# A change to a kernel

A Trainium2 kernel in raw Bass. Each change is traced through the code before it is run; then its result is given, and at the end why.

## The inputs

The reference program's inputs, by name, type and shape:

~~~text
x: float32 [8, 256, 256]
ctx_768: float32 [8, 120, 192]
L0_xattn_W_proj: float32 [192, 256]
L0_xattn_b_proj: float32 [256]
L0_xattn_g_state: float32 [256]
L0_xattn_beta_state: float32 [256]
L0_xattn_g_input: float32 [256]
L0_xattn_beta_input: float32 [256]
L0_xattn_g_out: float32 [256]
L0_xattn_beta_out: float32 [256]
L0_xattn_W_u: float32 [512, 256]
L0_xattn_b_u: float32 [256]
L0_xattn_W_r: float32 [512, 256]
L0_xattn_b_r: float32 [256]
L0_xattn_W_n: float32 [512, 256]
L0_xattn_b_n: float32 [256]
L1_xattn_ln1_g: float32 [256]
L1_xattn_ln1_b: float32 [256]
L1_xattn_a1_Wq: float32 [256, 1024]
L1_xattn_a1_Wk: float32 [256, 1024]
L1_xattn_a1_Wv: float32 [256, 1024]
L1_xattn_a1_Wo: float32 [1024, 256]
L1_xattn_a1_bo: float32 [256]
L1_xattn_ln2_g: float32 [256]
L1_xattn_ln2_b: float32 [256]
L1_xattn_a2_Wq: float32 [256, 1024]
L1_xattn_a2_Wk: float32 [192, 1024]
L1_xattn_a2_Wv: float32 [192, 1024]
L1_xattn_a2_Wo: float32 [1024, 256]
L1_xattn_a2_bo: float32 [256]
L1_xattn_ln3_g: float32 [256]
L1_xattn_ln3_b: float32 [256]
L1_xattn_ff_Wp: float32 [256, 2048]
L1_xattn_ff_bp: float32 [2048]
L1_xattn_ff_Wo: float32 [1024, 256]
L1_xattn_ff_bo: float32 [256]
~~~

## The kernel

This version passes the check below. Parts that the changes do not touch are left out, as marked.

~~~python
from collections import namedtuple
from contextlib import ExitStack
import concourse.bass as bass
from concourse import mybir
F32 = mybir.dt.float32
F32R = mybir.dt.float32r
ALU = mybir.AluOpType
ACT = mybir.ActivationFunctionType
AX = mybir.AxisListType
B, S, D = 8, 256, 256
SC, DC = 120, 192
HEADS, DH = 16, 64
PAIRS = HEADS // 2
FF = 1024
KT = D // 128
NT = S // 128
EPS = 1e-5
L0B = 2
# ... lines 19 to 24 stand in the diff
         "L1_xattn_ln1_g", "L1_xattn_ln1_b", "L1_xattn_ln2_g", "L1_xattn_ln2_b",
         "L1_xattn_ln3_g", "L1_xattn_ln3_b"]
NPC = KT * len(PCOLS) + 2 * FF // 128
ROWS = ["L0_xattn_b_proj", "L0_xattn_g_out", "L0_xattn_beta_out", "L1_xattn_a1_bo", "L1_xattn_a2_bo", "L1_xattn_ff_bo"]
WSETS = [["L0_xattn_W_proj", "L0_xattn_W_r", "L0_xattn_W_u", "L0_xattn_W_n"],
# ... lines 30 to 32 left out
KTILES = {"L0_xattn_W_proj": 2, "L0_xattn_W_r": 4, "L0_xattn_W_u": 4, "L0_xattn_W_n": 4,
# ... lines 34 to 36 left out
NCOL = {w: D if w.startswith("L0") or w.endswith("Wo") else 2 * FF if w.endswith("Wp") else HEADS * DH for w in KTILES}
WIDTH = {w: KTILES[w] * NCOL[w] for w in KTILES}
WCHUNKS = [-(-sum(WIDTH[w] for w in ws) // CH) for ws in WSETS]
HALF = CH // 2
AT = {"L0_xattn_W_proj": 0, "L0_xattn_W_r": 512, "L0_xattn_W_u": 1536, "L0_xattn_W_n": 2560,
# ... lines 42 to 57 stand in the diff
       columns(A2W + "q", 1), columns(A2W + "v", 1), whole(2, 6, 2048), whole(2, 7, 3072)] \
    + [whole(3, c, 4096 + c * CH) for c in range(4)] + [whole(3, 4, 0), whole(3, 5, 1024)]
Phase = namedtuple("Phase", "n cols gamma beta bias wo")
A1 = Phase(1, S, "L1_xattn_ln1_g", "L1_xattn_ln1_b", "L1_xattn_a1_bo", "L1_xattn_a1_Wo")
A2 = Phase(2, SC, "L1_xattn_ln2_g", "L1_xattn_ln2_b", "L1_xattn_a2_bo", "L1_xattn_a2_Wo")
FFN = Phase(3, 0, "L1_xattn_ln3_g", "L1_xattn_ln3_b", "L1_xattn_ff_bo", "L1_xattn_ff_Wo")
STEPS = 2 * B * PAIRS
# ... lines 65 to 80 left out
def build(nc, x, ctx_p, weights, params, rows, ident_in, x1_dram, x2_dram, x3_dram, out):
    es = ExitStack()
    with es:
        def sb(name, shape, dt=F32, where=es):
            return where.enter_context(nc.sbuf_tensor(name, shape, dt))
        def sem(name):
# ... lines 87 to 93 stand in the diff
        neg_half = sb("neg_half", [128, L0T])
        ve = sb("var_eps", [128, L0T])
        ve2 = sb("var_eps2", [128, L0T])
        negm = sb("neg_mean", [128, L0T])
# ... lines 98 to 116 left out
        with ExitStack() as l0:
            rb0 = sb("l0_rows_bc", [128, 3, D], where=l0)
            negmx = sb("l0_neg_mean_x", [128, L0T], where=l0)
            nmrx = sb("l0_neg_mean_rstd_x", [128, L0T], where=l0)
            x0 = sb("l0_x", [128, 2, L0T, D], where=l0)
            c0 = sb("l0_ctx", [SC, 2, L0B, D], where=l0)
            xTf = sb("l0_xT", [128, 2, KT, L0T * 128], where=l0)
# ... lines 124 to 130 stand in the diff
            tkh = sb("l0_tok_hi", [SC, L0B, D], F32R, where=l0)
            tkl = sb("l0_tok_lo", [SC, L0B, D], F32R, where=l0)
            nm0 = sb("l0_negmax", [128, L0T], where=l0)
            nms0 = sb("l0_negmax_scaled", [128, L0T], where=l0)
            sum0 = sb("l0_sum", [128, L0T], where=l0)
            e2 = sb("l0_eps_sum2", [128, L0T], where=l0)
            p0 = sb("l0_p", [128, L0T, SC], where=l0)
            pTh0 = sb("l0_pT_hi", [SC, L0T * 128], F32R, where=l0)
            pTl0 = sb("l0_pT_lo", [SC, L0T * 128], F32R, where=l0)
            rt = sb("l0_rhat", [128, L0T, D], where=l0)
            xh0 = sb("l0_xhat", [128, L0T, D], where=l0)
            psf = sb("l0_psT", [128, KT, L0T * 128], where=l0)
            psh = sb("l0_psT_hi", [128, KT, L0T * 128], F32R, where=l0)
            psl = sb("l0_psT_lo", [128, KT, L0T * 128], F32R, where=l0)
            inf = sb("l0_inT", [128, KT, L0T * 128], where=l0)
            inh = sb("l0_inT_hi", [128, KT, L0T * 128], F32R, where=l0)
            inl = sb("l0_inT_lo", [128, KT, L0T * 128], F32R, where=l0)
            tr = sb("l0_tanh_r", [128, KT, L0T * 128], where=l0)
            rph = sb("l0_rps_hi", [128, KT, L0T * 128], F32R, where=l0)
            rpl = sb("l0_rps_lo", [128, KT, L0T * 128], F32R, where=l0)
            tu = sb("l0_tanh_u", [128, KT, L0T * 128], where=l0)
            keep = sb("l0_keep", [128, KT, L0T * 128], where=l0)
            cand = sb("l0_cand", [128, KT, L0T * 128], where=l0)
            x1o = sb("l0_out", [128, L0T, D], where=l0)
        with ExitStack() as l1:
            xin = sb("x_in", [128, NT, D], where=l1)
            xhat = sb("xhat", [128, NT, D], where=l1)
            hf = xhat
            xb = sb("x_plus_bias", [128, 2, NT, D], where=l1)
            hh = sb("hT_hi", [128, 2, KT, S], F32R, where=l1)
            hl = sb("hT_lo", [128, 2, KT, S], F32R, where=l1)
            xo = sb("x_out", [128, NT, D], where=l1)
            with ExitStack() as att:
                qkh = sb("qkT_hi", [128, PAIRS, 2, S], F32R, where=att)
                qkl = sb("qkT_lo", [128, PAIRS, 2, S], F32R, where=att)
                vv = sb("v_hi_lo", [128, NT, HEADS * VW], F32R, where=att)
                p = sb("p", [128, 2, 2, NT * S], where=att)
                pTh = sb("pT_hi", [128, 2, 2, NT * S], F32R, where=att)
                pTl = sb("pT_lo", [128, 2, 2, NT * S], F32R, where=att)
                negmax = sb("negmax", [128, 2, NT, 2], where=att)
                expsum = sb("expsum", [128, 2, NT, 2], where=att)
                rs = sb("rsum", [128, 2, NT * 2], where=att)
                rT = sb("rsumT", [128, 2, S], where=att)
                ob = sb("oT_low_values", [128, S], where=att)
                of = sb("oT", [128, 2, S], where=att)
                on = sb("oT_scaled", [128, S], where=att)
                oh = sb("oT_hi", [128, PAIRS, S], F32R, where=att)
# ... lines 178 to 184 stand in the diff
            fu = p[:, 0, 1, :].rearrange("p (a n) -> p a n", a=2)
            fh = qkh[:, :, 0, :]
            fl = qkl[:, :, 0, :]
        bank = [es.enter_context(nc.psum_tensor(f"bank{i}", [128, 512], F32)) for i in range(8)]
# ... lines 189 to 193 left out
        staged = [sem(f"weights_staged{i}") for i in range(STAGES)]
        w_hi_ready = sem("w_hi_ready")
        w_ready = sem("w_ready")
        z = {n: sem("l0_" + n) for n in (
            "x_in0", "x_in1", "c_in0", "c_in1", "rows_in", "xT", "cT", "xT_full", "xT_hi", "xT_split", "cT_hi", "cT_split", "stats",
            "rstd", "xhat", "tokT", "tok", "tokT_hi", "tokT_split", "tok_full", "tok_hi", "tok_split", "scores",
            "negmax", "exp", "pT", "pT_hi", "pT_split", "routed", "rstats", "rrstd", "rhat", "psT", "ps_full",
            "ps_hi", "ps_split", "inT", "in_full", "in_hi", "in_split", "gate_r", "tanh_r", "rps", "rps_hi",
            "rps_split", "gate_u", "tanh_u", "kept", "gate_n", "cand", "new_step", "new", "new_tok", "ostats", "orstd",
            "ohat", "scaled", "out", "stored")}
# ... lines 204 to 210 stand in the diff
        def wcols(name, kt, lo_col, n):
            a = AT[name] + kt * NCOL[name] + lo_col
            return WH[:, a:a + n], WL[:, a:a + n]
        def load_weights(sp, first, last):
# ... lines 215 to 237 stand in the diff
            else:
                nc.vector.tensor_tensor(dst, src, hi, ALU.subtract).then_inc(w_ready, 1)
        def v_bank(b, c):
            return bank[7 if b < B or c == 0 else 3]
        def v_rows(b):
            return 128 if b < B else SC
        def v_src(b, c):
            return v_bank(b, c)[0:v_rows(b), :].rearrange("p (g e d) -> p g e d", g=4, e=2)
        def v_dst(b, c, low):
            part = vv[0:v_rows(b), c // 2, c % 2 * 4 * 2 * VW:(c % 2 + 1) * 4 * 2 * VW]
            part = part.rearrange("p (g s d) -> p g s d", g=4, s=4)
            return part[:, :, 1:3, :] if low else part[:, :, 0:4:3, :]
        def first_c():
            return bank[4][:, :].rearrange("p (k n) -> p k n", k=KT)[:, :, 0:L0B * SC]
        def first_tokT():
            return bank[4][:, :].rearrange("p (k n) -> p k n", k=KT)[:, :, 0:L0B * SC]
        def c_src():
            return bank[7][:, :].rearrange("p (k n) -> p k n", k=KT)[:, :, 0:SC]
        def k_bank(b, c):
            return bank[3 if c == 1 or b == B else 7]
        def k_src(b, c, e):
            return k_bank(b, c)[e * DH:(e + 1) * DH, 0:4 * SC].rearrange("p (g n) -> p g n", g=4)
# ... lines 260 to 267 left out
        def score_bank(G, e):
            return bank[(2 * G + e) % 3 if G < STEPS // 2 else G % 3]
        def scores_at(G, e, t):
            if G < STEPS // 2:
                return score_bank(G, e)[:, t * S:(t + 1) * S]
            return score_bank(G, e)[:, t * S + e * SC:t * S + (e + 1) * SC]
        def cols_of(G):
            return S if G < STEPS // 2 else SC
# ... lines 276 to 279 left out
        def _(sp):
            for a in (z, y):
                sp.sem_inc(a["stored"], 16)
            def batches(dram, first, n):
                return dram[bass.ds(first, n), :, :].rearrange("b (t p) d -> p (b t) d", p=128)
            def load_x(it):
                if it >= 2:
                    sp.wait_ge(z["xT"], it - 1)
                    sp.wait_ge(z["xhat"], it - 1)
                sp.dma_start(x0[:, it % 2, :, :], batches(x, it * L0B, L0B)).then_inc(z[f"x_in{it % 2}"], 16)
            def load_c(it):
# ... lines 291 to 297 stand in the diff
            load_c(0)
            sp.dma_start(ident[:, :], ident_in).then_inc(consts_in, 16)
            load_x(0)
            sp.dma_start(pp[:, :], params).then_inc(consts_in, 16)
            load_weights(sp, 0, 1)
            for i in range(len(ROWS)):
                sp.dma_start(row(ROWS[i]), rows[i:i + 1, :].partition_broadcast(128)).then_inc(z["rows_in"], 16)
            load_weights(sp, 1, STAGES)
            load_x(1)
            load_c(1)
            load_weights(sp, STAGES, 12 - STAGES)
# ... lines 309 to 312 left out
            load_weights(sp, 12 - STAGES, 12)
            for it in range(NI):
                store_first(it)
            sp.wait_ge(z["stored"], 16 * (NI + 1))
            source = (x1_dram, x2_dram, x3_dram)
            result = (x2_dram, x3_dram, out)
            def load(b):
                if b >= 1:
                    sp.wait_ge(y["xb"], b)
                    sp.wait_ge(y["xhat"], b * NT)
                if b >= B:
                    sp.wait_ge(y["stored"], 16 * (b - B + 2))
                sp.dma_start(xin[:, :, :], batches(source[b // B], b % B, 1)).then_inc(y["in"], 16)
# ... lines 326 to 343 stand in the diff
                    sp.dma_start(rT[e * DH:(e + 1) * DH, G % 2, :], sums_dram[G % 2, e:e + 1, :].partition_broadcast(DH)
                                 ).then_inc(y["rT"], 16)
            load(0)
            load_context(B)
# ... lines 348 to 354 stand in the diff
                    load(b + 2)
                if i == 5 and B < b + 2 < 2 * B:
                    load_context(b + 2)
                if b == 1 and i < 4:
                    load_weights(sp, 12 + i, 13 + i)
                if b == B - 1 and i >= 2 and i < 6:
                    load_weights(sp, 14 + i, 15 + i)
                if b == B + 1 and i < 4:
# ... lines 363 to 368 stand in the diff
                    load(b + 2)
                store(b)
            sp.wait_ge(y["stored"], 16 * (3 * B + 1))
        @block.gpsimd
        def _(pool):
            nc.gpsimd.memset(neg_half[:, :], -0.5).then_inc(neg_half_ready, 1)
            pool.wait_ge(neg_half_ready, 1)
            def scale_and_shift(inv, var, shift, nm, stats, done, it):
                pool.wait_ge(stats, it + 1)
                nc.gpsimd.tensor_tensor(inv[:, :], var[:, :], neg_half[:, :], ALU.pow).then_inc(done, 1)
                pool.wait_ge(done, 2 * it + 1)
                nc.gpsimd.tensor_tensor(shift[:, :], nm[:, :], inv[:, :], ALU.mult).then_inc(done, 1)
# ... lines 381 to 388 left out
            def gain_out(it):
# ... lines 390 to 392 left out
                nc.gpsimd.tensor_tensor(x1o[:, :, :], x1o[:, :, :],
                                        row("L0_xattn_g_out").unsqueeze(1).broadcast_to([128, L0T, D]),
                                        ALU.mult).then_inc(z["scaled"], 1)
                pool.wait_ge(z["scaled"], it + 1)
                nc.gpsimd.tensor_tensor(x1o[:, :, :], x1o[:, :, :],
                                        row("L0_xattn_beta_out").unsqueeze(1).broadcast_to([128, L0T, D]),
# ... lines 399 to 427 left out
            def add_bias(b):
# ... lines 429 to 431 left out
                nc.gpsimd.tensor_tensor(xb[:, b % 2, :, :], xin[:, :, :],
                                        row(phase_of(b).bias).unsqueeze(1).broadcast_to([128, NT, D]),
                                        ALU.add).then_inc(y["xb"], 1)
            def split_o(G):
                pool.wait_ge(y["o_sum"], G + 1)
                pool.wait_ge(y["rT"], 32 * (G + 1))
                if G >= 1:
                    pool.wait_ge(y["o_lo"], G)
                nc.gpsimd.tensor_tensor(on[:, :].rearrange("p (t q) -> p t q", t=NT),
                                        of[:, G % 2, :].rearrange("p (t q) -> p t q", t=NT),
                                        rT[:, G % 2, :].rearrange("p (q t) -> p t q", t=NT),
                                        ALU.mult).then_inc(y["o_norm"], 1)
                pool.wait_ge(y["o_norm"], G + 1)
                nc.gpsimd.tensor_tensor(oh[:, G % PAIRS, :], on[:, :], ones[:, :], ALU.mult).then_inc(y["o_hi"], 1)
                pool.wait_ge(y["o_hi"], G + 1)
                nc.gpsimd.tensor_tensor(ol[:, G % PAIRS, :], on[:, :], oh[:, G % PAIRS, :].bitcast(F32),
                                        ALU.subtract).then_inc(y["o_lo"], 1)
# ... lines 449 to 467 left out
        def _(act):
# ... lines 469 to 478 left out
            def hi_context(it):
                act.wait_ge(z["cT"], it + 1)
                nc.scalar.copy(cTh[:, :, :], first_c()).then_inc(z["cT_hi"], 1)
# ... lines 482 to 496 left out
            def hi_pT(it):
                act.wait_ge(z["pT"], it + 1)
                nc.scalar.copy(pTh0[:, :], bank[2][0:SC, :]).then_inc(z["pT_hi"], 1)
# ... lines 500 to 596 left out
            def round_context(b):
                act.wait_ge(y["cT"], b - B + 1)
                nc.scalar.copy(ch[:, :, :], c_src()).then_inc(y["cT_hi"], 1)
# ... lines 600 to 609 left out
            def round_pT(G):
                r, n = (128, NT * S) if cols_of(G) == S else (SC, S)
                for e in range(2):
                    act.wait_ge(y["pT"], 2 * G + e + 1)
                    nc.scalar.copy(pTh[0:r, G % 2, e, 0:n], bank[4 + e][0:r, 0:n]).then_inc(y["pT_hi"], 1)
            def copy_low_values(G):
                act.wait_ge(y["o"], G + 1)
                if G >= 1:
                    act.wait_ge(y["o_sum"], G)
                nc.scalar.copy(ob[0:DH, :], bank[6][DH:128, 0:S])
                nc.scalar.copy(ob[DH:128, :], bank[6][0:DH, S:2 * S]).then_inc(y["o_low"], 1)
# ... lines 621 to 668 left out
            def step_cross(G):
# ... lines 670 to 690 left out
                if b == B and i in (3, 4):
                    act.wait_ge(y["wo"], B)
# ... lines 693 to 696 left out
            def feed_forward(b):
                it = b - 2 * B
                for j in range(FF // 128):
                    act.wait_ge(y["up"], it * 8 + j + 1)
                    if 8 * it + j >= 2:
                        act.wait_ge(y["glu"], it * 8 + j - 1)
                    nc.scalar.activation(gl[:, j % 2, :], bank[j % 4][:, S:2 * S], ACT.Gelu,
                                         bias=pp[:, NPC - 8 + j:NPC - 7 + j]).then_inc(y["gelu"], 1)
# ... lines 705 to 712 left out
            def round_f(it, j):
                act.wait_ge(y["glu"], it * 8 + j + 1)
# ... lines 715 to 727 left out
            for G in range(STEPS // 2):
                step_self(G)
            for G in range(STEPS // 2, STEPS):
# ... lines 731 to 734 left out
        def _(dve):
            dve.wait_ge(consts_in, 16 * 2)
            def statistics(src, dst, n, sm, base):
                for t in range(n):
                    nc.vector.bn_stats(st6[:, t, :], src(t)).then_inc(sm, 1)
                dve.wait_ge(sm, base + n)
                apart(dve)
                for t in range(n):
                    nc.vector.bn_aggr(dst[:, t, :], st6[:, t, :]).then_inc(sm, 1)
                dve.wait_ge(sm, base + 2 * n)
                for t in range(n):
                    nc.vector.tensor_scalar(dst[:, t, 1:2], dst[:, t, 1:2], EPS, None, ALU.add).then_inc(sm, 1)
            def normalise(dst, src, stat, inv, n, done):
                for t in range(n):
                    nc.vector.tensor_scalar(dst(t), src(t), stat[:, t, 0:1], inv[:, t:t + 1],
                                            ALU.subtract, ALU.mult).then_inc(done, 1)
            steps = 0
            def moments(src, dst):
                nonlocal steps
                for t in range(L0T):
                    last = nc.vector.bn_stats(st6[:, t, :], src(t))
# ... lines 756 to 758 left out
                for t in range(L0T):
                    last = nc.vector.bn_aggr(dst[:, t, :], st6[:, t, :])
# ... lines 761 to 770 left out
            def lo_xT(it):
                for kt in range(KT):
                    dve.wait_ge(z["xT_hi"], KT * it + kt + 1)
                    last = nc.vector.tensor_tensor(xTl[:, kt, :], bank[(5, 0)[kt]][:, :], xTh[:, kt, :].bitcast(F32),
                                                   ALU.subtract)
# ... lines 776 to 783 stand in the diff
                    last = nc.vector.scalar_tensor_tensor(out=tTl[:, m, :], in0=first_tokT()[:, m, :],
                                                          scalar=pcol("L0_xattn_b_proj", m),
                                                          in1=tTh[:, m, :].bitcast(F32), op0=ALU.add, op1=ALU.subtract)
                last.then_inc(z["tokT_split"], 1)
            def full_tokens(it):
# ... lines 789 to 791 left out
                nc.vector.tensor_tensor(tkf[:, :, :], bank[4][0:SC, :].rearrange("p (b n) -> p b n", b=L0B),
                                        row("L0_xattn_b_proj")[0:SC].unsqueeze(1).broadcast_to([SC, L0B, D]),
                                        ALU.add).then_inc(z["tok_full"], 1)
            def lo_tokens(it):
                dve.wait_ge(z["tok_hi"], it + 1)
                nc.vector.tensor_tensor(tkl[:, :, :], tkf[:, :, :], tkh[:, :, :].bitcast(F32),
                                        ALU.subtract).then_inc(z["tok_split"], 1)
            def max_first(it):
# ... lines 800 to 803 left out
                nc.vector.tensor_scalar(nms0[:, :], nm0[:, :], D ** -0.5, None, ALU.mult).then_inc(z["negmax"], 1)
            def lo_pT(it):
                dve.wait_ge(z["pT_hi"], it + 1)
                nc.vector.tensor_tensor(pTl0[:, :], bank[2][0:SC, :], pTh0[:, :].bitcast(F32),
                                        ALU.subtract).then_inc(z["pT_split"], 1)
            def lo_state(it):
                for kt in range(KT):
                    dve.wait_ge(z["ps_hi"], KT * it + kt + 1)
                    last = nc.vector.tensor_tensor(psl[:, kt, :], psf[:, kt, :], psh[:, kt, :].bitcast(F32),
                                                   ALU.subtract)
                last.then_inc(z["ps_split"], 1)
            def lo_routed(it):
                for kt in range(KT):
                    dve.wait_ge(z["in_hi"], KT * it + kt + 1)
                    last = nc.vector.tensor_tensor(inl[:, kt, :], inf[:, kt, :], inh[:, kt, :].bitcast(F32),
                                                   ALU.subtract)
                last.then_inc(z["in_split"], 1)
            def routed_stats(it):
# ... lines 822 to 828 left out
                moments(lambda t: bank[(1, 3)[t // 2]][:, t % 2 * D:(t % 2 + 1) * D], mv2)
                nc.vector.tensor_scalar(negm2[:, :], mv2[:, :, 0], -1.0, None, ALU.mult)
                nc.vector.tensor_tensor(ve2[:, :], mv2[:, :, 1], e2[:, :], ALU.add).then_inc(z["rstats"], 1)
            def out_stats(it):
# ... lines 833 to 835 left out
                moments(lambda t: bank[(1, 3)[t // 2]][:, t % 2 * D:(t % 2 + 1) * D], mv)
                nc.vector.tensor_scalar(negm[:, :], mv[:, :, 0], -1.0, None, ALU.mult)
                nc.vector.tensor_scalar(ve[:, :], mv[:, :, 1], 4.0 * EPS, None, ALU.add).then_inc(z["ostats"], 1)
            def first_layer(it):
# ... lines 840 to 855 left out
                for m in range(KT):
                    dve.wait_ge(z["rps_hi"], it * KT + m + 1)
                    nc.vector.scalar_tensor_tensor(out=rpl[:, m, :], in0=tr[:, m, :], scalar=0.5,
                                                   in1=rph[:, m, :].bitcast(F32), op0=ALU.mult,
                                                   op1=ALU.subtract).then_inc(z["rps_split"], 1)
# ... lines 861 to 879 left out
                for m in range(KT):
# ... lines 881 to 885 left out
                    nc.vector.tensor_tensor(cand[:, m, :], cand[:, m, :], keep[:, m, :], ALU.subtract
# ... lines 887 to 916 left out
                                            ).then_inc(y["h_full"], 1)
            def prepare_lo(b):
                dve.wait_ge(y["h_hi"], b + 1)
                nc.vector.tensor_tensor(hl[:, b % 2, :, :], hf[:, :, :], hh[:, b % 2, :, :].bitcast(F32),
# ... lines 921 to 928 stand in the diff
                    for e in range(2):
                        nc.vector.tensor_reduce(negmax[:, G % 2, :, e],
                                                score_bank(G, e)[:, :].rearrange("p (t n) -> p t n", t=NT),
# ... lines 932 to 935 left out
                        score_bank(G, 0)[:, :].rearrange("p (t n) -> p t n", t=NT)[:, :, 0:2 * SC]
                        .rearrange("p t (e n) -> p t e n", e=2), AX.X, ALU.max, negate=True
                    ).then_inc(y["negmax"], 2)
# ... lines 939 to 945 stand in the diff
                r, n = (128, NT * S) if cols_of(G) == S else (SC, S)
                for e in range(2):
                    dve.wait_ge(y["pT_hi"], 2 * G + e + 1)
                    nc.vector.tensor_tensor(pTl[0:r, G % 2, e, 0:n], bank[4 + e][0:r, 0:n],
                                            pTh[0:r, G % 2, e, 0:n].bitcast(F32),
                                            ALU.subtract).then_inc(y["pT_lo"], 1)
            def add_low_values(G):
                dve.wait_ge(y["o_low"], G + 1)
                if G >= 2:
                    dve.wait_ge(y["o_norm"], G - 1)
                nc.vector.tensor_tensor(of[0:DH, G % 2, :], bank[6][0:DH, 0:S], ob[0:DH, :], ALU.add)
                nc.vector.tensor_tensor(of[DH:128, G % 2, :], bank[6][DH:128, S:2 * S], ob[DH:128, :], ALU.add
                                        ).then_inc(y["o_sum"], 1)
            def residual(b):
                dve.wait_ge(y["xb"], b + 1)
                dve.wait_ge(y["stored"], 16 * (b + 1))
                if b < 2 * B:
                    dve.wait_ge(y["wo"], b + 1)
                else:
                    dve.wait_ge(y["down"], 8 * (b - 2 * B + 1))
                for t in range(NT):
                    acc = bank[7][:, t * D:(t + 1) * D] if b < 2 * B else bank[7 - t][:, 0:D]
                    last = nc.vector.tensor_tensor(xo[:, t, :], acc, xb[:, b % 2, t, :], ALU.add)
                last.then_inc(y["out"], 1)
            def self_low(b, g):
                dve.wait_ge(y["qk_hi"], products_until(b, g))
                nc.vector.tensor_tensor(qkl[:, g, :, :], qk_src(), qkh[:, g, :, :].bitcast(F32),
                                        ALU.subtract).then_inc(y["qk_lo"], 1)
            def keys_low(b, c):
                dve.wait_ge(y["qk_hi"], key_product(b, c))
                for e in range(2):
                    last = nc.vector.tensor_tensor(k_dst(kdl, c, e), k_src(b, c, e), k_dst(kdh, c, e).bitcast(F32),
                                                   ALU.subtract)
                last.then_inc(y["qk_lo"], 1)
            def queries_low(b, c):
                dve.wait_ge(y["qk_hi"], query_product(b, c))
                nc.vector.tensor_tensor(qkl[:, 2 * c:2 * c + 2, 0, :], q_src(b, c),
                                        qkh[:, 2 * c:2 * c + 2, 0, :].bitcast(F32),
                                        ALU.subtract).then_inc(y["qk_lo"], 1)
            def values_low(b, c):
                dve.wait_ge(y["v_hi"], value_product(b, c))
                nc.vector.tensor_tensor(v_dst(b, c, True), v_src(b, c), v_dst(b, c, False).bitcast(F32),
                                        ALU.subtract).then_inc(y["v_lo"], 1)
# ... lines 989 to 1077 left out
            def f_low(it, j):
                dve.wait_ge(y["f_hi"], it * 8 + j + 1)
                nc.vector.tensor_tensor(fl[:, j, :], fu[:, j % 2, :], fh[:, j, :].bitcast(F32),
                                        ALU.subtract).then_inc(y["f_lo"], 1)
            def feed_forward(b):
                it = b - 2 * B
                for j in range(FF // 128):
                    dve.wait_ge(y["gelu"], it * 8 + j + 1)
                    if 8 * it + j >= 2:
                        dve.wait_ge(y["f_lo"], it * 8 + j - 1)
                    nc.vector.scalar_tensor_tensor(out=fu[:, j % 2, :], in0=bank[j % 4][:, 0:S],
                                                   scalar=pp[:, NPC - 16 + j:NPC - 15 + j], in1=gl[:, j % 2, :],
                                                   op0=ALU.add, op1=ALU.mult).then_inc(y["glu"], 1)
                    if j >= 1:
                        f_low(it, j - 1)
                    if it == 0 and j == 1:
                        add_low_values(STEPS - 1)
# ... lines 1095 to 1121 left out
            for G in range(STEPS // 2):
                step_self(G)
            for G in range(STEPS // 2, STEPS):
# ... lines 1125 to 1128 left out
        def _(pe):
            def product(dst, terms):
                n = len(terms)
                for i, ((lh, ll), (rh, rl)) in enumerate(terms):
                    nc.tensor.matmul(dst, lh, rh, start=(i == 0), stop=False)
                    nc.tensor.matmul(dst, lh, rl, start=False, stop=False)
# ... lines 1135 to 1140 stand in the diff
                    pe.wait_ge(z["ps_full"], KT * it)
                for t in range(L0T):
                    for kt in range(KT):
                        last = nc.tensor.transpose(bank[(5, 0)[kt]][:, t * 128:(t + 1) * 128],
# ... lines 1145 to 1151 stand in the diff
                    for kt in range(KT):
                        last = nc.tensor.transpose(bank[4][:, kt * 256 + c * SC:kt * 256 + (c + 1) * SC],
                                                   c0[:, it % 2, c, kt * 128:(kt + 1) * 128], ident[0:SC, 0:SC])
                last.then_inc(z["cT"], 1)
# ... lines 1156 to 1172 stand in the diff
                pe.wait_ge(z["tokT_split"], it + 1)
                if it >= 1:
                    pe.wait_ge(z["pT_split"], it)
                for t in range(L0T):
                    tt, cc = slice(t * 128, (t + 1) * 128), slice(t // NT * SC, (t // NT + 1) * SC)
                    last = product(bank[2][:, t * 128:t * 128 + SC],
                                   [((xTh[:, kt, tt], xTl[:, kt, tt]), (tTh[:, kt, cc], tTl[:, kt, cc]))
                                    for kt in range(KT)])
                last.then_inc(z["scores"], 1)
            def first_pT(it):
# ... lines 1183 to 1185 left out
                last.then_inc(z["pT"], 1)
            def first_routed(it):
# ... lines 1188 to 1193 left out
                for t in range(L0T):
                    tt = slice(t * 128, (t + 1) * 128)
                    last = product(bank[(1, 3)[t // 2]][:, t % 2 * D:(t % 2 + 1) * D],
                                   [((pTh0[:, tt], pTl0[:, tt]), (tkh[:, t // NT, :], tkl[:, t // NT, :]))])
                last.then_inc(z["routed"], 1)
            def state_T(it):
# ... lines 1200 to 1203 left out
                for t in range(L0T):
                    for kt in range(KT):
                        last = nc.tensor.transpose(bank[(5, 0)[kt]][:, t * 128:(t + 1) * 128],
                                                   xh0[:, t, kt * 128:(kt + 1) * 128], ident[:, :])
# ... lines 1208 to 1215 left out
            def new_T(it):
                pe.wait_ge(z["new"], KT * (it + 1))
                pe.wait_ge(z["in_full"], KT * min(it + 2, NI))
                for t in range(L0T):
                    for kt in range(KT):
                        last = nc.tensor.transpose(
                            bank[(1, 3)[t // 2]][:, t % 2 * D + kt * 128:t % 2 * D + (kt + 1) * 128],
                            cand[:, kt, t * 128:(t + 1) * 128], ident[:, :])
                last.then_inc(z["new_tok"], 1)
            def gate_part(dst, name, m, k0, part, start, stop):
                for kt in range(KT):
                    wh, wl = wcols(name, k0 + kt, m * 128, 128)
                    nc.tensor.matmul(dst, wh, part[0][:, kt, :], start=start and kt == 0, stop=False)
                    nc.tensor.matmul(dst, wh, part[1][:, kt, :], start=False, stop=False)
                    last = nc.tensor.matmul(dst, wl, part[0][:, kt, :], start=False, stop=stop and kt == KT - 1)
# ... lines 1231 to 1284 left out
            def prepare(b, bk):
                pe.wait_ge(y["xhat"], NT * (b + 1))
                for t in range(NT):
                    for kt in range(KT):
                        last = nc.tensor.transpose(bank[bk][:, kt * S + t * 128:kt * S + (t + 1) * 128],
# ... lines 1290 to 1296 stand in the diff
                last.then_inc(y["cT"], 1)
            def scores(G):
                b, g = divmod(G, PAIRS)
                if 1 <= G < STEPS // 2:
                    pe.wait_ge(y["exp"], 2 * G - 1)
                if G >= STEPS // 2:
                    pe.wait_ge(y["exp"], max(STEPS, 2 * G - 4))
# ... lines 1304 to 1306 left out
                for t in range(NT):
                    tt = slice(t * 128, (t + 1) * 128)
                    if b < B:
                        for n, (lhs, rhs) in enumerate(((qkh, qkh), (qkh, qkl), (qkl, qkh))):
# ... lines 1311 to 1315 left out
                    else:
                        last = product(score_bank(G, 0)[:, t * S:t * S + 2 * SC],
                                       [((qkh[:, g, 0, tt], qkl[:, g, 0, tt]), (kdh[:, g, :], kdl[:, g, :]))])
                last.then_inc(y["scores"], 1)
            def transpose_p(G):
                cols = cols_of(G)
                for e in range(2):
                    pe.wait_ge(y["exp"], 2 * G + e + 1)
                    if G >= 1:
                        pe.wait_ge(y["pT_lo"], 2 * G + e - 1)
# ... lines 1326 to 1331 left out
                    last.then_inc(y["pT"], 1)
            def weighted_values(G):
# ... lines 1334 to 1336 left out
                if G >= 1:
                    pe.wait_ge(y["o_sum"], G)
                pe.wait_ge(y["pT_lo"], 2 * G + 2)
                pe.wait_ge(y["v_lo"], values_until(b, g))
                for e in range(2):
                    dst = bank[6][:, e * S:(e + 1) * S]
                    for j in range(tiles):
                        vs = vv[0:r, j, (2 * g + e) * VW:(2 * g + e + 1) * VW]
                        pc = slice(j * S, (j + 1) * S)
                        nc.tensor.matmul(dst, vs, pTh[0:r, G % 2, e, pc], start=(j == 0), stop=False)
                        last = nc.tensor.matmul(dst, vs, pTl[0:r, G % 2, e, pc], start=False, stop=(j == tiles - 1))
                last.then_inc(y["o"], 1)
            def project_out(b, first, last_g):
# ... lines 1350 to 1356 left out
                for g in range(first, last_g):
                    pe.wait_ge(y["o_lo"], b * PAIRS + g + 1)
                    for t in range(NT):
                        tt = slice(t * 128, (t + 1) * 128)
                        wh, wl = wcols(phase_of(b).wo, g, 0, D)
                        dst = bank[7][:, t * D:(t + 1) * D]
                        nc.tensor.matmul(dst, oh[:, g, tt], wh, start=(g == 0 and t == 0), stop=False)
                        nc.tensor.matmul(dst, oh[:, g, tt], wl, start=False, stop=False)
                        last = nc.tensor.matmul(dst, ol[:, g, tt], wh, start=False,
                                                stop=(g == PAIRS - 1 and t == NT - 1))
                if last_g == PAIRS:
                    last.then_inc(y["wo"], 1)
            def hidden(b):
                return [(hh[:, b % 2, kt, :], hl[:, b % 2, kt, :]) for kt in range(KT)]
            def project_self(b, g):
# ... lines 1372 to 1377 left out
                for i, w in enumerate((A1W + "q", A1W + "k")):
                    last = product(bank[3][:, i * S:(i + 1) * S],
                                   [(wcols(w, kt, g * 128, 128), h[kt]) for kt in range(KT)])
                last.then_inc(y["qk"], 1)
            def project_values(b, c):
                if value_product(b, c) >= 2:
                    pe.wait_ge(y["v_lo"], value_product(b, c) - 1)
                if b < B:
# ... lines 1386 to 1390 left out
                    left = [(hh[:, b % 2, kt, tt], hl[:, b % 2, kt, tt]) for kt in range(KT)]
                else:
                    pe.wait_ge(y["cT_lo"], b - B + 1)
                    pe.wait_ge(y["qk_lo"], (query_product(b, 0) if b == B else key_product(b, 0)) if c == 0
# ... lines 1395 to 1404 stand in the diff
                    pe.wait_ge(y["qk_lo"], key_product(b, c) - 1)
# ... lines 1406 to 1414 stand in the diff
                if c == 0:
                    pe.wait_ge(y["v_lo"], values_until(b - 1, 7))
                else:
                    pe.wait_ge(y["qk_lo"], query_product(b, c) - 1)
# ... lines 1419 to 1421 left out
                for g in range(2):
                    last = product(q_bank(b, c)[:, g * S:(g + 1) * S],
                                   [(wcols(A2W + "q", kt, (2 * c + g) * 128, 128), h[kt]) for kt in range(KT)])
# ... lines 1425 to 1461 left out
            def step_cross(G):
                b, i = divmod(G, PAIRS)
                more = b + 1 < 2 * B
                if G + 1 < STEPS:
# ... lines 1466 to 1494 left out
            def feed_forward(b):
# ... lines 1496 to 1499 left out
                for j in range(FF // 128):
                    if 8 * it + j >= 4:
                        pe.wait_ge(y["glu"], it * 8 + j - 3)
# ... lines 1503 to 1506 left out
                    last.then_inc(y["up"], 1)
# ... lines 1508 to 1520 left out
            def down(it, j):
                pe.wait_ge(y["f_lo"], it * 8 + j + 1)
                for t in range(NT):
                    tt = slice(t * 128, (t + 1) * 128)
                    wh, wl = wcols("L1_xattn_ff_Wo", j, 0, D)
                    dst = bank[7 - t][:, 0:D]
# ... lines 1527 to 1532 left out
            pe.wait_ge(y["cT_lo"], 1)
# ... lines 1534 to 1546 left out
def kernel(**inputs):
# ... lines 1548 to 1555 left out
        kt = -(-k // 128)
# ... lines 1557 to 1560 left out
    for ws, n in zip(WSETS, WCHUNKS):
        packed = _np.zeros((128, n * CH), f32)
        at = 0
# ... lines 1564 to 1584 left out
~~~

## The check

Each version is built for the chip and then run in the instruction-level simulator with its race detector on. The run must end, and the outputs must be finite and agree with the reference within bounds. A version can fail by a data race, a semaphore race, a deadlock, NaN or inf, wrong values, a read of memory that it has not written, or a refusal by the build. The simulator fills memory that was never written with NaN and refuses most reads of bytes that still belong to an earlier tile.

## Change 1, to the kernel above

~~~diff
--- before.py
+++ after.py
@@ -19,6 +19,7 @@
 L0T = L0B * NT
 CH = 1024
 STAGES = 4
+RC = DC - 128
 VW = 2 * DH
 PCOLS = ["L0_xattn_g_state", "L0_xattn_beta_state", "L0_xattn_g_input", "L0_xattn_beta_input",
          "L0_xattn_b_u", "L0_xattn_b_r", "L0_xattn_b_n", "L0_xattn_b_proj",
@@ -42,16 +43,21 @@
       "L1_xattn_a1_Wv": 0, "L1_xattn_a1_Wo": 2048, "L1_xattn_a1_Wq": 4096, "L1_xattn_a1_Wk": 6144,
       "L1_xattn_a2_Wv": 0, "L1_xattn_a2_Wo": 2048, "L1_xattn_a2_Wq": 4096, "L1_xattn_a2_Wk": 6144,
       "L1_xattn_ff_Wp": 4096, "L1_xattn_ff_Wo": 0}
+A1W, A2W = "L1_xattn_a1_W", "L1_xattn_a2_W"
 Unit = namedtuple("Unit", "src at width half scaled")
 def whole(phase, chunk, at):
     c = sum(WCHUNKS[:phase]) + chunk
-    return Unit(((c, 0), (c, HALF)), at, CH, 0, False)
+    return Unit(((c, 0, HALF, 0, False), (c, HALF, HALF, HALF, False)), at, CH, 0, False)
 def columns(name, half):
     phase = [name in ws for ws in WSETS].index(True)
     c = sum(WCHUNKS[:phase]) + 2 * WSETS[phase].index(name)
-    return Unit(((c, half * HALF), (c + 1, half * HALF)), AT[name], 2 * CH, half, name.endswith("Wq"))
-A1W, A2W = "L1_xattn_a1_W", "L1_xattn_a2_W"
-UNITS = [whole(0, c, c * CH) for c in range(4)] \
+    twice = name in (A2W + "k", A2W + "v")
+    return Unit(((c, half * HALF, HALF, 0, False), (c + 1, half * HALF, HALF, HALF, twice)),
+                AT[name], 2 * CH, half, name.endswith("Wq"))
+def staged_until(n):
+    return sum(16 * sum(1 + twice for *_, twice in UNITS[m].src) for m in range(n % STAGES, n + 1, STAGES))
+FIRST = Unit(((0, 0, D, 0, False), (0, D, D, D, True), (0, 2 * D, HALF, HALF, False)), 0, CH, 0, False)
+UNITS = [FIRST] + [whole(0, c, c * CH) for c in range(1, 4)] \
     + [columns(A1W + "q", 0), columns(A1W + "k", 0), columns(A1W + "q", 1), columns(A1W + "k", 1)] \
     + [columns(A1W + "v", 0), columns(A1W + "v", 1), whole(1, 6, 2048), whole(1, 7, 3072)] \
     + [columns(A2W + "v", 0), columns(A2W + "k", 0), columns(A2W + "q", 0), columns(A2W + "k", 1),
@@ -87,7 +93,7 @@
             return es.enter_context(nc.semaphore(name))
         WH = sb("w_hi", [128, 8 * CH], F32R)
         WL = sb("w_lo", [128, 8 * CH], F32R)
-        stage = sb("w_stage", [128, STAGES, 2, HALF])
+        stage = sb("w_stage", [128, STAGES, CH])
         pp = sb("params_pp", [128, NPC])
         rb = sb("rows_bc", [128, 3, D])
         ident = sb("ident", [128, 128])
@@ -124,7 +130,7 @@
             xTh = sb("l0_xT_hi", [128, KT, L0T * 128], F32R, where=l0)
             xTl = sb("l0_xT_lo", [128, KT, L0T * 128], F32R, where=l0)
             cTh = sb("l0_cT_hi", [128, KT, L0B * SC], F32R, where=l0)
-            cTl = sb("l0_cT_lo", [128, KT, L0B * SC], F32R, where=l0)
+            cTl = sb("l0_cT_lo", [128, L0B * SC], F32R, where=l0)
             tTh = sb("l0_tokT_hi", [128, KT, L0B * SC], F32R, where=l0)
             tTl = sb("l0_tokT_lo", [128, KT, L0B * SC], F32R, where=l0)
             tkf = sb("l0_tok", [SC, L0B, D], where=l0)
@@ -178,7 +184,7 @@
                 ol = sb("oT_lo", [128, PAIRS, S], F32R, where=att)
                 cin = sb("ctx_in", [SC, D], where=att)
                 ch = sb("cT_hi", [128, KT, SC], F32R, where=att)
-                cl = sb("cT_lo", [128, KT, SC], F32R, where=att)
+                cl = sb("cT_lo", [128, SC], F32R, where=att)
             kdh = qkh[:, :, 1, 0:2 * SC]
             kdl = qkl[:, :, 1, 0:2 * SC]
             gl = p[:, 0, 0, :].rearrange("p (a n) -> p a n", a=2)
@@ -204,7 +210,7 @@
         y = {n: sem("l1_" + n) for n in (
             "in", "xb", "stats", "rstd", "xhat", "hT", "h_full", "h_hi", "h_split", "out", "stored", "c_in", "cT",
             "cT_hi", "cT_lo", "qk", "qk_hi", "qk_lo", "v", "v_hi", "v_lo", "scores", "negmax", "exp", "rsum",
-            "rsum_row", "rT", "pT", "pT_hi", "pT_lo", "o", "o_low", "o_sum", "o_norm", "o_hi", "o_lo", "wo", "up", "gelu", "glu",
+            "rsum_row0", "rsum_row1", "rT", "pT", "pT_hi", "pT_lo", "o", "o_low", "o_sum", "o_norm", "o_hi", "o_lo", "wo", "up", "gelu", "glu",
             "f_hi", "f_lo", "down")}
         NI = B // L0B
         sums_dram = nc.dram_tensor("rsums_dram", (2, 2, S), F32, kind="Internal").ap()
@@ -215,23 +221,28 @@
             for n in range(first, last):
                 if n >= STAGES:
                     sp.wait_ge(w_ready, n - STAGES + 1)
-                for i, (c, col) in enumerate(UNITS[n].src):
-                    sp.dma_start(stage[:, n % STAGES, i, :], weights[c][:, col:col + HALF]).then_inc(staged[n % STAGES], 16)
+                for c, col, width, at, twice in UNITS[n].src:
+                    dst, src, done = stage[:, n % STAGES, at:at + width], weights[c][:, col:col + width], staged[n % STAGES]
+                    if twice:
+                        sp.dma_start(dst[0:RC, :], src[0:RC, :]).then_inc(done, 16)
+                        sp.dma_start(dst[RC:2 * RC, :], src[0:RC, :]).then_inc(done, 16)
+                    else:
+                        sp.dma_start(dst, src).then_inc(done, 16)
         def unit_of(buf, n):
             u = UNITS[n]
             part = buf[:, u.at:u.at + u.width].rearrange("p (a n) -> p a n", a=2)
             return part[:, :, u.half * HALF:(u.half + 1) * HALF]
         def weights_hi(act, n):
-            act.wait_ge(staged[n % STAGES], 32 * (n // STAGES + 1))
-            src, dst = stage[:, n % STAGES, :, :], unit_of(WH, n)
+            act.wait_ge(staged[n % STAGES], staged_until(n))
+            src, dst = stage[:, n % STAGES, :].rearrange("p (a n) -> p a n", a=2), unit_of(WH, n)
             if UNITS[n].scaled:
                 nc.scalar.mul(dst, src, DH ** -0.5).then_inc(w_hi_ready, 1)
             else:
                 nc.scalar.copy(dst, src).then_inc(w_hi_ready, 1)
         def weights_lo(dve, n):
-            dve.wait_ge(staged[n % STAGES], 32 * (n // STAGES + 1))
+            dve.wait_ge(staged[n % STAGES], staged_until(n))
             dve.wait_ge(w_hi_ready, n + 1)
-            src, dst, hi = stage[:, n % STAGES, :, :], unit_of(WL, n), unit_of(WH, n).bitcast(F32)
+            src, dst, hi = stage[:, n % STAGES, :].rearrange("p (a n) -> p a n", a=2), unit_of(WL, n), unit_of(WH, n).bitcast(F32)
             if UNITS[n].scaled:
                 nc.vector.scalar_tensor_tensor(out=dst, in0=src, scalar=DH ** -0.5, in1=hi,
                                                op0=ALU.mult, op1=ALU.subtract).then_inc(w_ready, 1)
@@ -291,7 +302,8 @@
                 if it >= 2:
                     sp.wait_ge(z["cT"], it - 1)
                 csrc = ctx_p[bass.ds(it * L0B, L0B), :, :].rearrange("b s d -> s b d")
-                sp.dma_start(c0[:, it % 2, :, :], csrc).then_inc(z[f"c_in{it % 2}"], 16)
+                sp.dma_start(c0[:, it % 2, :, 0:DC], csrc[:, :, 0:DC]).then_inc(z[f"c_in{it % 2}"], 16)
+                sp.dma_start(c0[:, it % 2, :, DC:D], csrc[:, :, 128:DC]).then_inc(z[f"c_in{it % 2}"], 16)
             def store_first(it):
                 sp.wait_ge(z["out"], it + 1)
                 sp.dma_start(batches(x1_dram, it * L0B, L0B), x1o[:, :, :]).then_inc(z["stored"], 16)
@@ -326,18 +338,20 @@
             def load_context(b):
                 if b > B:
                     sp.wait_ge(y["cT"], b - B)
-                sp.dma_start(cin[:, :], ctx_p[bass.ds(b - B, 1), :, :].rearrange("b s d -> (b s) d")
-                             ).then_inc(y["c_in"], 16)
+                csrc = ctx_p[bass.ds(b - B, 1), :, :].rearrange("b s d -> (b s) d")
+                sp.dma_start(cin[:, 0:DC], csrc[:, 0:DC]).then_inc(y["c_in"], 16)
+                sp.dma_start(cin[:, DC:D], csrc[:, 128:DC]).then_inc(y["c_in"], 16)
             def store(b):
                 sp.wait_ge(y["out"], b + 1)
                 sp.dma_start(batches(result[b // B], b % B, 1), xo[:, :, :]).then_inc(y["stored"], 16)
-            def spread_sums(G):
+            def send_sums(G):
                 sp.wait_ge(y["rsum"], G + 1)
                 if G >= 2:
                     sp.wait_ge(y["rT"], 32 * (G - 1))
                 sp.dma_start(sums_dram[G % 2, :, :].rearrange("e (q t) -> q e t", t=NT),
-                             rs[:, G % 2, :].rearrange("q (e t) -> q e t", e=2)).then_inc(y["rsum_row"], 16)
-                sp.wait_ge(y["rsum_row"], 16 * (G + 1))
+                             rs[:, G % 2, :].rearrange("q (e t) -> q e t", e=2)).then_inc(y[f"rsum_row{G % 2}"], 16)
+            def spread_sums(G):
+                sp.wait_ge(y[f"rsum_row{G % 2}"], 16 * (G // 2 + 1))
                 if G >= 2:
                     sp.wait_ge(y["o_norm"], G - 1)
                 for e in range(2):
@@ -348,7 +362,9 @@
             load(1)
             for G in range(STEPS):
                 b, i = divmod(G, PAIRS)
-                spread_sums(G)
+                send_sums(G)
+                if G >= 1:
+                    spread_sums(G - 1)
                 if i == 3 and b >= 1:
                     store(b - 1)
                 if i == 4:
@@ -363,6 +379,7 @@
                     load_weights(sp, 20 + i, 21 + i)
                 if b == 2 * B - 1 and i in (6, 7):
                     load_weights(sp, 18 + i, 19 + i)
+            spread_sums(STEPS - 1)
             store(2 * B - 1)
             for b in range(2 * B, 3 * B):
                 if b + 2 < 3 * B:
@@ -776,8 +793,9 @@
                 last.then_inc(z["xT_split"], 1)
             def lo_context(it):
                 dve.wait_ge(z["cT_hi"], it + 1)
-                nc.vector.tensor_tensor(cTl[:, :, :], first_c(), cTh[:, :, :].bitcast(F32),
-                                        ALU.subtract).then_inc(z["cT_split"], 1)
+                nc.vector.tensor_tensor(cTl[:, :], first_c()[:, 0, :], cTh[:, 0, :].bitcast(F32), ALU.subtract)
+                nc.vector.tensor_tensor(cTh[RC:2 * RC, 1, :], first_c()[RC:2 * RC, 1, :],
+                                        cTh[RC:2 * RC, 1, :].bitcast(F32), ALU.subtract).then_inc(z["cT_split"], 1)
             def lo_tokensT(it):
                 dve.wait_ge(z["tokT_hi"], it + 1)
                 for m in range(KT):
@@ -921,8 +939,9 @@
                                         ALU.subtract).then_inc(y["h_split"], 1)
             def context_low(b):
                 dve.wait_ge(y["cT_hi"], b - B + 1)
-                nc.vector.tensor_tensor(cl[:, :, :], c_src(), ch[:, :, :].bitcast(F32),
-                                        ALU.subtract).then_inc(y["cT_lo"], 1)
+                nc.vector.tensor_tensor(cl[:, :], c_src()[:, 0, :], ch[:, 0, :].bitcast(F32), ALU.subtract)
+                nc.vector.tensor_tensor(ch[RC:2 * RC, 1, :], c_src()[RC:2 * RC, 1, :],
+                                        ch[RC:2 * RC, 1, :].bitcast(F32), ALU.subtract).then_inc(y["cT_lo"], 1)
             def row_max(G):
                 dve.wait_ge(y["scores"], G + 1)
                 if cols_of(G) == S:
@@ -939,7 +958,7 @@
             def inverse_sums(G):
                 dve.wait_ge(y["exp"], 2 * G + 2)
                 if G >= 2:
-                    dve.wait_ge(y["rsum_row"], 16 * (G - 1))
+                    dve.wait_ge(y[f"rsum_row{G % 2}"], 16 * (G // 2))
                 nc.vector.reciprocal(rs[:, G % 2, :].rearrange("p (e t) -> p e t", e=2), expsum[:, G % 2, :, :].rearrange("p t e -> p e t")
                                      ).then_inc(y["rsum"], 1)
             def pT_low(G):
@@ -1135,6 +1154,12 @@
                     last = nc.tensor.matmul(dst, ll, rh, start=False, stop=(i == n - 1))
                 return last
             pe.wait_ge(consts_in, 16 * 2)
+            def context_product(dst, w, x, weights_stay):
+                (wh0, wl0), (wh1, wl1), (xh0, xl0, x1) = *w, x
+                pairs = ((wh0, xh0), (wh0, xl0), (wl0, xh0), (wh1, x1), (wl1, x1))
+                for i, (a, c) in enumerate(pairs):
+                    last = nc.tensor.matmul(dst, *((a, c) if weights_stay else (c, a)), start=(i == 0), stop=(i == 4))
+                return last
             def first_xT(it):
                 pe.wait_ge(z[f"x_in{it % 2}"], 16 * (it // 2 + 1))
                 if it >= 1:
@@ -1145,7 +1170,7 @@
                                                    x0[:, it % 2, t, kt * 128:(kt + 1) * 128], ident[:, :])
                 last.then_inc(z["xT"], 1)
             def first_cT(it):
-                pe.wait_ge(z[f"c_in{it % 2}"], 16 * (it // 2 + 1))
+                pe.wait_ge(z[f"c_in{it % 2}"], 32 * (it // 2 + 1))
                 if it >= 1:
                     pe.wait_ge(z["tok_full"], it)
                 for c in range(L0B):
@@ -1156,17 +1181,17 @@
             def first_tokensT(it):
                 pe.wait_ge(z["cT_split"], it + 1)
                 for m in range(KT):
-                    last = product(bank[4][:, m * 256:m * 256 + L0B * SC],
-                                   [(wcols("L0_xattn_W_proj", kt, m * 128, 128), (cTh[:, kt, :], cTl[:, kt, :]))
-                                    for kt in range(KT)])
+                    last = context_product(bank[4][:, m * 256:m * 256 + L0B * SC],
+                                           [wcols("L0_xattn_W_proj", kt, m * 128, 128) for kt in range(KT)],
+                                           (cTh[:, 0, :], cTl[:, :], cTh[:, 1, :]), True)
                 last.then_inc(z["tokT"], 1)
             def first_tokens(it):
                 pe.wait_ge(z["tokT_split"], it + 1)
                 for c in range(L0B):
                     cc = slice(c * SC, (c + 1) * SC)
-                    last = product(bank[4][0:SC, c * D:(c + 1) * D],
-                                   [((cTh[:, kt, cc], cTl[:, kt, cc]), wcols("L0_xattn_W_proj", kt, 0, D))
-                                    for kt in range(KT)])
+                    last = context_product(bank[4][0:SC, c * D:(c + 1) * D],
+                                           [wcols("L0_xattn_W_proj", kt, 0, D) for kt in range(KT)],
+                                           (cTh[:, 0, cc], cTl[:, cc], cTh[:, 1, cc]), False)
                 last.then_inc(z["tok"], 1)
             def first_scores(it):
                 pe.wait_ge(z["xT_split"], it + 1)
@@ -1290,7 +1315,7 @@
                                                    xhat[:, t, kt * 128:(kt + 1) * 128], ident[:, :])
                 last.then_inc(y["hT"], 1)
             def context(b):
-                pe.wait_ge(y["c_in"], 16 * (b - B + 1))
+                pe.wait_ge(y["c_in"], 32 * (b - B + 1))
                 for kt in range(KT):
                     last = nc.tensor.transpose(bank[7][:, kt * 256:kt * 256 + SC], cin[:, kt * 128:(kt + 1) * 128],
                                                ident[0:SC, 0:SC])
@@ -1395,10 +1420,13 @@
                                else query_product(b, 3))
                     if b == B:
                         pe.wait_ge(w_ready, (13, 18)[c])
-                    left = [(ch[:, kt, :], cl[:, kt, :]) for kt in range(KT)]
-                name = (A1W if b < B else A2W) + "v"
-                product(v_bank(b, c)[0:v_rows(b), :],
-                        [(left[kt], wcols(name, kt, c % 2 * 512, 512)) for kt in range(KT)]).then_inc(y["v"], 1)
+                w = [wcols((A1W if b < B else A2W) + "v", kt, c % 2 * 512, 512) for kt in range(KT)]
+                dst = v_bank(b, c)[0:v_rows(b), :]
+                if b < B:
+                    last = product(dst, list(zip(left, w)))
+                else:
+                    last = context_product(dst, w, (ch[:, 0, :], cl[:, :], ch[:, 1, :]), False)
+                last.then_inc(y["v"], 1)
             def project_keys(b, c):
                 pe.wait_ge(y["cT_lo"], b - B + 1)
                 if c == 1 or b == B:
@@ -1406,9 +1434,9 @@
                 if b == B:
                     pe.wait_ge(w_ready, (14, 16)[c])
                 for g in range(4):
-                    last = product(k_bank(b, c)[:, g * SC:(g + 1) * SC],
-                                   [(wcols(A2W + "k", kt, (4 * c + g) * 128, 128), (ch[:, kt, :], cl[:, kt, :]))
-                                    for kt in range(KT)])
+                    last = context_product(k_bank(b, c)[:, g * SC:(g + 1) * SC],
+                                           [wcols(A2W + "k", kt, (4 * c + g) * 128, 128) for kt in range(KT)],
+                                           (ch[:, 0, :], cl[:, :], ch[:, 1, :]), True)
                 last.then_inc(y["qk"], 1)
             def project_queries(b, c):
                 pe.wait_ge(y["h_split"], b + 1)
~~~

### Trace

1. Inventory, in the diff's order.
 - `RC` = 192 - 128 = 64 is new.
 - `A1W, A2W` move up. `Unit.src` entries become five-tuples; `staged_until`, `FIRST` and `UNITS` are new or altered.
 - `stage` is now `[128, STAGES, CH]`. `cTl` and `cl` lose their second k tile.
 - `rsum_row` becomes `rsum_row0` and `rsum_row1`.
 - `load_weights`, `weights_hi` and `weights_lo` take new slices and thresholds.
 - `load_c` and `load_context` issue two DMAs each.
 - `spread_sums` is split into `send_sums` and `spread_sums`, the latter one step later, with the last one after the loop.
 - `lo_context` and `context_low` write two pieces, one in place in `cTh` or `ch`.
 - `inverse_sums` waits on the semaphore of its parity.
 - `context_product` is new, used for tokens, values and keys; the `c_in` waits become multiples of 32.

2. Do the staging columns tile the stage? `FIRST` writes 0:256, 256:512 and 512:1024, so all 1024 columns. Its middle piece goes twice, from source rows 0:64 into rows 0:64 and 64:128, so all 128 partitions are written. `whole` writes 0:512 and 512:1024. `columns` writes chunk c to 0:512 and chunk c+1 to 512:1024. The rearranged stage is `[p, 2, 512]`, matching `unit_of` for widths 1024 and 2048. W_proj has width 2*256 at 0, and W_r starts at 512, so only W_proj's second k tile is doubled. No gap remains.

3. Do the thresholds count the increments? Unit 0 issues four DMAs, 64, and `staged_until(0)` is 16*(1+2+1) = 64. Unit 4 adds 32, giving 96. Unit 12 (A2 Wv half 0) is 1+2 pieces, 48; slot 0 sums 64+32+32+48 = 176. Slot 1 through unit 1 gives 32. Can a later unit's DMAs fill a wait early? Unit n is issued only after `w_ready >= n - STAGES + 1`, hence after both readers of unit n-4 have finished, so every threshold is the full total issued. The Trainium skill's DMA page warns that two DMAs in flight sharing a semaphore make intermediate counts meaningless; here only the full count is awaited.

4. Context loads. Columns 0:192 and 192:256 of `c0` and `cin` are written, the latter from source columns 128:192. Both shapes have 64 columns in the second part. For it = 0, 2, 6 the PE waits 32, 64, 128 on `c_in0`; `load_c(it)` follows `cT >= it - 1`, so slot it-2 was already awaited and read. For `cin`, b = B waits 32 and b = B+7 waits 256; `load_context(b)` waits `cT >= b - B` first. Each transpose of columns 128:256 therefore puts the real values in partitions 0:64 and their copy in 64:128.

5. In-place low part. ACT's `copy` writes all of `cTh` and increments `cT_hi`. DVE waits for it, subtracts k tile 0 into `cTl`, then overwrites `cTh[64:128, 1, :]` with PSUM minus itself. Are the operands legal? Output and inputs start at partition 64 with 64 partitions, and only one tensor input is in PSUM. Thus the two-SBUF-input quadrant hang of the Trainium skill's VectorE page does not arise. Input and output name identical elements, and the first subtraction touches another k tile. The unsignalled first instruction precedes the signalled second on the same queue, which the skill calls strict FIFO for VectorE. The PE reads only after `cT_split`.

6. Can ACT's next full write of `cTh` meet old readers? `first_cT(it)` waits `tok_full >= it`, which follows `tok` of the earlier iteration, and ACT waits `cT >= it + 1`. For `ch`, keys and values of b are PE reads issued before `context(b+1)`, and `round_context` waits its `cT`; matmuls complete in program order by the skill. The exact PE placement is left out, but this change does not move it.

7. Does the algebra hold? For k tile 0: wh·xh + wh·xl + wl·xh. For tile 1, the weight is [W;W] and x1 is [xh;xl], so wh1·x1 is wh·xh + wh·xl, and wl1·x1 is wl·xh + wl·xl. The extra last term only refines. `start` falls on i = 0 and `stop` on i = 4. `weights_stay` True gives lhs = weight, as the old calls for tokensT and keys; False gives lhs = context, as old tokens and values. The doubled weights W_proj, A2 Wk and A2 Wv all feed `context_product`; A1 Wv keeps `product` and undoubled rows.

8. Sums semaphores. G = 0: send, row0 reaches 16. G = 1: send, row1 reaches 16, then spread(0) waits row0 >= 16. G = 2: `send_sums` waits rT >= 32, exactly spread(0), the reader of sums_dram[0]; then spread(1). At G = 65, 65 - 1 = 64 spreads were issued (0..63) and the wait is 2048 = 32*64. After the loop, spread(127) waits row1 >= 16*64, the 64 odd sends. Can rT mix? spread(G+1) is issued only after send(G+2) saw 32*(G+1), so Pool's wait for `32 * (G + 1)` cannot be met by spread(G+1).

9. `inverse_sums(G)` waits 16*(G//2): for G = 2, 16; for G = 127, 16*63, the sends of 1..125. send(G) on that parity follows `rsum >= G + 1`, so it cannot meet the wait. `rT[G%2]` is guarded by `o_norm >= G - 1`, covering split_o(G-2).

10. Does the later spread close a cycle? spread(G-1) now needs rsum(G), hence exp(G) and scores(G). `add_low_values(G)` waits `o_norm >= G - 1`, thus spread(G-2), issued once rsum(G-1) exists. That leaves slack. PE's `step_cross` begins with scores(G+1) before any wait on later outputs. PE's `project_out` needs o_lo of its own g; its placement is left out.

11. SP itself: at i == 3 `store(b-1)` needs o_lo up to step 8b-1, whose spread was issued at loop 8b. At i == 4 `load(b+2)` waits `xb >= b + 2` before spread(8b+4) is issued. Whether Pool places `add_bias(b+1)` behind split_o(8b+4) stands in lines left out; nothing printed shows it. At i == 7 of the last batch, unit 25 waits `w_ready >= 22`, units staged much earlier. After the loop, spread(127) precedes store(2B-1), whose residual needs it.

12. Weighing. Counts, tiling, operands and algebra agree. The riskiest new access is the in-place write of `cTh[RC:2 * RC, 1, :]`, closed by `dve.wait_ge(z["cT_hi"], it + 1)` and the PE's wait on `cT_split`. The remaining doubt is a possible cycle through the delayed spread in unseen Pool or PE order. The forecast is a pass, with deadlock as the likeliest alternative.

Verdict before the run: it passes the check (chance of passing: 80 in 100).

### Result

The version failed with a semaphore race.

~~~text
SemaphoreRace: Pool (I-2392) waits for semaphore $197 l1_rT >= 4064, which can be met by SP (I-1167) (incremented it to 4048), SP (I-1168) (incremented it to 4064) and also by SP (I-1174) (incremented it to 4080), SP (I-1175) (incremented it to 4096): on hardware the wait may pass after either.
~~~

## Trying a fix

Pool's wait `y["rT"] >= 4064` is 32 * 127, the one in `split_o(126)`. SP's increments to 4048 and 4064 are the two DMAs of `spread_sums(126)`; those to 4080 and 4096 belong to `spread_sums(127)`. Step 8 relied on `send_sums(G + 2)`, which waits for 32 * (G + 1) before `spread_sums(G + 1)`. For G = 126 that would be `send_sums(128)`, and `STEPS` is 128, so it does not exist. The added `spread_sums(STEPS - 1)` after the loop waits only for `rsum_row1` at 1024 and `o_norm` at 126. The send behind 1024 was issued before `spread_sums(126)`, and 126 is reached by `split_o(125)`. A repair must put spread 127 behind both increments of spread 126; only this tail lacks the wait that the loop supplies.

~~~diff
--- before.py
+++ after.py
@@ -380,4 +380,5 @@
                 if b == 2 * B - 1 and i in (6, 7):
                     load_weights(sp, 18 + i, 19 + i)
+            sp.wait_ge(y["rT"], 32 * (STEPS - 1))
             spread_sums(STEPS - 1)
             store(2 * B - 1)
~~~

SP now sees 32 * 127 = 4064 before it issues the last two DMAs, so their increments come after those that Pool's wait counts. Both DMAs behind 4064 are already issued at that point, so the wait can be met without anything later on SP. The other parity counts and the `c_in` and staging totals stay as they were and agree with their issues. The remaining risk is a fault hidden behind this one, likely in an order that left-out lines decide. Chance of passing: 88 in 100.

The patched version passed the check.

The run confirms that ordering the last spread behind its predecessor clears the race, and no second fault shows; the patched version was not run on a chip. The patch cures the fault and keeps the whole change. It gives up the overlap of the last two spreads. The "must" of the try is too strict: increments ordered after Pool's wait for 4064 would be safe too, and one semaphore per parity for `rT`, as the change already does for `rsum_row0` and `rsum_row1`, is another place to mend and could keep that overlap.

## Why change 1 failed

The deciding rule is on the Trainium skill's DMA page: two DMAs in flight on one semaphore may fill a wait with a mixture of their increments.

Before the change, each `spread_sums(G)` awaited its own `rsum_row` DMA, issued after spread(G-1). Likely that kept the spreads apart: these DMAs have outer sizes 128 or 64, hence 16 engines, and the same page makes a semaphore write land after that engine's earlier writes.

On a chip Pool could multiply with stale parts of `rT[:, 0, :]`; harm was not run.

The trace in hindsight. Step 8 went wrong: "spread(G+1) is issued only after send(G+2) saw 32*(G+1), so Pool's wait for `32 * (G + 1)` cannot be met by spread(G+1)." That was stated for every G but holds only up to 125. The step did visit the last spread, but checked only its `row1 >= 16*64` wait and never put it against Pool's last wait but one. The printed lines sufficed: `spread_sums(STEPS - 1)` stands outside the loop, and the body of `spread_sums` contains no wait on `rT`.

Step 12's "Counts, tiling, operands and algebra agree" carried the mistake on, and the remaining doubt went to a deadlock, which the patched version did not show. The counts of step 3, such as 176 for stage slot 0, hold. Step 4 has a slip that did not cause the failure: it names `it = 6` and a wait of 128, but `NI = B // L0B` is 4, so `c_in0` is awaited only at 32 and 64.

To carry over. When a DMA is delayed by one loop step and finished after the loop, check the call in the epilogue separately: list which wait of the next trip had separated it from the previous DMA on the same semaphore, and see whether that wait still exists, or whether something else puts the last increments after the earlier ones or after the wait that counts those.
